# Hybrid scan-convolution, windowed attention and mixture-of-experts block over sixteen images

A Trainium2 kernel in raw Bass, and a series of changes to it. Each change is traced through the code, then its result is given.

The kernel takes sixteen images through a group norm with a scan-based mixing stage, windowed attention and a four-expert feed-forward stage. Each engine has its own instruction stream: the tensor engine fills `PSUM` banks, the scalar and vector engines empty them, the pool engine does powers, products and copies, and DMAs move rows and images. A loop of `B - 1` trips runs `attention(i)` and `experts(i)`, while on the tensor, scalar and vector engines `conv_first(i + 1)` and `conv_second(i + 1)` are generators stepped between their instructions; image 0 has a prologue and image 15 an epilogue. Ordering between engines is by semaphores that only count up, and `at(name, i, k)` gives the threshold `i * PER[name] + k`.

## The inputs

The reference program's inputs, by name, type and shape:

~~~text
x: float32 [16, 192, 32, 32]
L0_conv_row_a_logit: float32 [16]
L0_conv_row_U: float32 [16, 8]
L0_conv_row_V: float32 [16, 8]
L0_conv_row_Win: float32 [16, 192]
L0_conv_row_bin: float32 [16]
L0_conv_row_Wg: float32 [16, 192]
L0_conv_row_bg: float32 [16]
L0_conv_row_Wout: float32 [192, 16]
L0_conv_row_bout: float32 [192]
L0_conv_row_Wskip: float32 [192, 192]
L0_conv_row_bskip: float32 [192]
L0_conv_col_a_logit: float32 [16]
L0_conv_col_U: float32 [16, 8]
L0_conv_col_V: float32 [16, 8]
L0_conv_col_Win: float32 [16, 192]
L0_conv_col_bin: float32 [16]
L0_conv_col_Wg: float32 [16, 192]
L0_conv_col_bg: float32 [16]
L0_conv_col_Wout: float32 [192, 16]
L0_conv_col_bout: float32 [192]
L0_conv_col_Wskip: float32 [192, 192]
L0_conv_col_bskip: float32 [192]
L0_conv_g1_w: float32 [32, 192]
L0_conv_g1_b: float32 [32]
L0_conv_g2_w: float32 [192, 32]
L0_conv_g2_b: float32 [192]
L0_conv_norm_w: float32 [192]
L0_conv_norm_b: float32 [192]
L1_attn_Wq: float32 [192, 192]
L1_attn_bq: float32 [192]
L1_attn_Wk: float32 [192, 192]
L1_attn_bk: float32 [192]
L1_attn_Wv: float32 [192, 192]
L1_attn_bv: float32 [192]
L1_attn_Wo: float32 [192, 192]
L1_attn_bo: float32 [192]
L1_ffn_gate_w: float32 [192, 4]
L1_ffn_gate_b: float32 [4]
L1_ffn_w1: float32 [4, 192, 768]
L1_ffn_b1: float32 [4, 768]
L1_ffn_w2: float32 [4, 768, 192]
L1_ffn_b2: float32 [4, 192]
~~~

## The kernel

This version passes the check below. Parts that the changes do not touch are left out, as marked.

~~~python
from contextlib import ExitStack
import concourse.bass as bass
from concourse import mybir
F32 = mybir.dt.float32
F16 = mybir.dt.float16
BF16 = mybir.dt.bfloat16
ALU = mybir.AluOpType
ACT = mybir.ActivationFunctionType
AX = mybir.AxisListType
B, C, GH, GW = 16, 192, 32, 32
T = GH * GW
NT = T // 128
NP = NT // 2
HC = C // 2
S = 16
KP, KC = 128 // S, GW // (128 // S)
HEADS, HD = 6, 32
HH = HEADS // 2
PAD = 16
QB = 93
NB = (T - 1) // QB
KW = QB + 2 * PAD
KS = KW + 1
QS = QB + 1
E, HID = 4, 768
HK = HID // 128
NH = 512
NHALF = T // NH
GROUP = C // 32
NCHUNK = NHALF * E * HK
LINKS_FIRST, LINKS = 14, 44
X_UP, W_UP, H_UP = 1024.0, 64.0, 8.0
NEG = -1e30
PER = dict(
    x_loaded=16, gn_channel=1, gn_mean=1, gn_spread=1, gn_var=1, gn_eps=1, gn_rstd=1, xg_ready=2, xs_ready=2,
    proj_done=1, tanh_done=1, gu_ready=2, gu_moved=16 * 2 * KP, scan_done=1, hs_copied=1, hs_moved=16 * 2 * KP,
    hs_permuted=1, hs_placed=16, xgT_done=NP, h1_read=NP, mixln_eps=1, mixln_rstd=1, h1_pre=1,
    h1_gelu=1, h1T_done=1, h1T_copied=1, mix_done=NP, mix_tanh=NP, mixed=NP,
    ln1_eps=1, ln1_rstd=1, xn1_ready=2, xn1T_done=1, win_act=1, win_dve=1, piece_done=18, piece_act=9, piece_dve=9,
    score_done=2 * NB, max_done=2 * NB, exp_done=2 * NB, pT_done=2 * NB, pT_copied=2 * NB, pv_done=NB,
    o_normed=NB, cls_weight=1, cls_exp=1, cls_coef=1, cls_mult=1, cls_sum=1, oT_done=6, oT_copied=6,
    wo_done=NP, x2_ready=NP, ln2_eps=1, ln2_rstd=1, xn2_ready=1, xn2T_done=1, xh_ready=2, xl_ready=2,
    route_done=1, route_shift=1, route_exp=1, gates_ready=1,
    ffn1_done=NCHUNK, gelu_done=NCHUNK, hh_ready=NCHUNK, hl_ready=NCHUNK, ffn2_chunk=NCHUNK,
    ffn_added=NHALF * E, out_stored=32,
)
def window_view(t, offset, dims):
    base = t[:]
    return bass.AP(tensor=base.tensor, offset=base.offset + offset, ap=[[base.ap[0][0], dims[0]]] + dims[1:])
def hybrid_kernel(nc, x, proj_w, y_wa, y_wb, y_scale, eye, gavg, cavg, norm_w, norm_b, g1_wT, g1_b, g2_wT, bias_row,
                  scan_v, scan_u, scan_a, wq, wk, wv, wo, bq, bk, bv, mask, w1a, w1b, w2, b1, gate_wa, gate_wb,
                  gate_b, before, after, out, powers):
    ctx = ExitStack()
    with ctx:
        def sb(name, shape, dt=F32):
            return ctx.enter_context(nc.sbuf_tensor(name, shape, dt))
        def sem(name):
            return ctx.enter_context(nc.semaphore(name))
        EYE = sb("EYE", [128, 128])
        EYEB = sb("EYEB", [QS, QS], BF16)
        GAVG = sb("GAVG", [HC, HC])
        MASKB = sb("MASKB", [QS, 3, HH * KS], BF16)
        PROJ = sb("PROJ", [97, 2, 128])
        WY = sb("WY", [113, 2, C])
# ... lines 65 to 67 left out
        SCAN = sb("SCAN", [128, 2, 2 * KC - 1, 128])
        WQ, WK, WV, WO = (sb(n, [HC, 2, C]) for n in ("WQ", "WK", "WV", "WO"))
        BQ, BQS, BK, BV = (sb(n, [HC, 2]) for n in ("BQ", "BQS", "BK", "BV"))
# ... lines 71 to 78 left out
        GWAH, GWAL, GWB = (sb(n, [128, E], F16) for n in ("GWAH", "GWAL", "GWB"))
        GB = sb("GB", [128, E])
        BEFORE, AFTER = sb("BEFORE", [128, E, E]), sb("AFTER", [128, E, E])
        MHALF = sb("MHALF", [128, 8])
        SPARES = sb("SPARES", [1, 2])
        SPARE, PSPARE = SPARES[:, 0:1], SPARES[:, 1:2]
        XR = sb("XR", [HC, 2, T])
        XG = sb("XG", [113, 2, T])
        XS = sb("XS", [HC, 2, T])
        GST = sb("GST", [HC, 2, 2, 6])
        MV = sb("MV", [HC, 2, 2])
        GM, GD, GV, GR, GR1, GNB = (sb(n, [HC, 2]) for n in ("GM", "GD", "GV", "GR", "GR1", "GNB"))
        TGU = sb("TGU", [128, T])
        TG, GU = TGU[64:128, :], TGU[0:64, :]
        HST = TGU[0:S, :].rearrange("s (w h) -> s w h", w=GW)
        GUP = sb("GUP", [128, 2, KC, GW])
        HSP = sb("HSP", [128, 2, KC, GW])
        TST = sb("TST", [128, NT, 6])
        TMV = sb("TMV", [128, NT, 2])
        TV, TR = sb("TV", [128, NT]), sb("TR", [128, NT])
        H1 = sb("H1", [128, NT, 32])
        H1T = sb("H1T", [128, 2, 128])
        TM = sb("TM", [128, 2 * C])
        EM = sb("EM", [128, 2 * C])
        X1 = sb("X1", [128, NT, C])
        XN = sb("XN", [128, NT, 256])
        X2 = sb("X2", [128, NT, C])
        XW = sb("XW", [HC, 2, NB, KS])
        QT = sb("QT", [HC, 2, NB, QS])
        KBD = sb("KBD", [HC, 2, NB, HH, KS])
        VW = sb("VW", [KS, NB, C])
        NMX = sb("NMX", [QS, NB, 2, HH])
        DEN = sb("DEN", [QS, NB, 2, HH])
        RDEN = sb("RDEN", [QS, NB, 2, HH])
        PS = sb("PS", [QS, 2, HH, KS])
        PT = sb("PT", [KS, 2, HH, QS])
        OS = XW[0:QS].rearrange("p a b k -> p (a b k)")[:, 0:NB * C].rearrange("p (b c) -> p b c", b=NB)
        OT = QT[:].rearrange("p a b q -> p (a b q)")[:, 0:2 * T].rearrange("p (a t) -> p a t", a=2)
        CM = sb("CM", [1, HEADS])
        CW = sb("CW", [1, NB, HEADS])
        CSUM = sb("CSUM", [1, HEADS])
        CP = VW[0:1, :, :]
        CO = sb("CO", [1, C])
        XH = sb("XH", [128, 2, T], F16)
        XL = sb("XL", [128, 2, T], F16)
        SC = sb("SC", [128, NT, E])
        SE = sb("SE", [128, NT, E])
        SM = sb("SM", [128, NT])
        CMPA, CMPB = sb("CMPA", [128, NT, E, E]), sb("CMPB", [128, NT, E, E])
        WIN = sb("WIN", [128, NT, E])
        GATE = sb("GATE", [128, NT, E])
        HF = sb("HF", [128, 2, NH])
        HST2 = HF[0:S].rearrange("s a b -> s (a b)")
        HHI = sb("HHI", [128, 2, NH], F16)
        HLO = sb("HLO", [128, 2, NH], F16)
        PSUM = ctx.enter_context(nc.psum_tensor("PSUM", [128, 8, 512], F32))
        Q = PSUM[:, 0:4, :]
        weights_ready = sem("weights_ready")
        with ExitStack() as setup:
            def ssem(name):
                return setup.enter_context(nc.semaphore(name))
# ... lines 140 to 143 left out
            STG = setup.enter_context(nc.sbuf_tensor("STG", [128, 1, 8], F32))
            Y_A, Y_B = XN[0:113, 0:2, 0:C], XN[0:113, 2:4, 0:C]
            YSC = SM[0:113, 0:1]
            NW, NBI, CAVG = STG[0:HC, 0, 0:2], STG[0:HC, 0, 2:4], XN[0:HC, 4, 0:HC]
            G1W = X1[0:HC, 0, 0:64].rearrange("p (j o) -> p j o", j=2)
            G1N = X1[0:HC, 1, 0:64].rearrange("p (j o) -> p j o", j=2)
            NBB = X1[0:HC, 2:4, 0:128]
            G1B = XN[0:1, 5, 0:32]
            ONE1 = XN[0:1, 5, 32:160]
            PW = OS[0:2 * S, :, :].rearrange("p a b -> p (a b)")[:, 0:32 * 32].rearrange("p (k s) -> p k s", k=32)
            MIR = XG[0:2 * S, :, :].rearrange("p a b -> p (a b)")[:, 0:63 * 32].rearrange("p (k s) -> p k s", k=63)
            SV = GUP[0:S, 0, 0, 0:2 * S]
            SU = GUP[0:S, 0, 1, 0:2 * S]
            SA = GUP[0:2 * S, 0, 2, 0:1]
            SIG = GUP[0:2 * S, 0, 2, 1:2]
            DIA = GUP[0:2 * S, 0, 3, 0:2 * S]
            AT = GUP[0:2 * S, 1, 0, 0:2 * S]
            ROW = XR[0:1, 0:2, :].rearrange("p a b -> p (a b)")[:, 0:6 * C]
            ROWR = XS[0:1, 0:2, :].rearrange("p a b -> p (a b)")[:, 0:6 * C]
            ROWP = QT[0:1, :, :, :].rearrange("p a b c -> p (a b c)")[:, 0:9 * C].bitcast(BF16)
            with nc.Block() as block:
                PIECE = 1536
                STAGE = [X1[:].rearrange("p a b -> p (a b)"), XN[:].rearrange("p a b -> p (a b)")[:, 0:PIECE]]
# ... lines 167 to 186 left out
                def _(sp):
                    for dst, src in small:
                        sp.dma_start(dst, src).then_inc(loaded, 16)
                    sp.wait_ge(rows_split, 1)
                    sp.dma_start(ROWS3[:], ROWP.rearrange("p (k n) -> p k n", k=3)).then_inc(rows_moved, 16)
                    sp.wait_ge(powers_stored, 1)
                    sp.dma_start(powers, MIR).then_inc(scan_loaded, 16)
                    sp.wait_ge(scan_loaded, 16)
                    for kind in range(2):
                        for i in range(KP):
                            src = bass.AP(tensor=powers.tensor,
                                          offset=powers.offset + kind * S * 63 * 32 + kind * S + (31 - 24 - i) * 32,
                                          ap=[[63 * 32, S], [KP * 32, 2 * KC - 1], [32, KP], [1, S]])
                            for d in range(2 * KC - 1):
                                s1 = bass.AP(tensor=powers.tensor, offset=src.offset + d * KP * 32,
                                             ap=[[63 * 32, S], [32, KP], [1, S]])
                                sp.dma_start(SCAN[S * i:S * i + S, kind, d, :].rearrange("p (k s) -> p k s", k=KP), s1
                                             ).then_inc(scan_loaded, 16)
                    sp.wait_ge(setup_done, 1)
                    for n, (_, _, src) in enumerate(pieces):
                        if n >= 2:
                            sp.wait_ge(piece_free, n - 1)
                        sp.dma_start(STAGE[n % 2], src).then_inc(piece_loaded[n % 2], 16)
                    sp.wait_ge(scan_loaded, 16 * (1 + 2 * KP * (2 * KC - 1)))
                    sp.wait_ge(rows_moved, 16)
# ... lines 212 to 215 left out
                    def link(ins):
                        n_dve[0] += 1
                        ins.then_inc(dve_step, 1)
                        dve.wait_ge(dve_step, n_dve[0])
# ... lines 220 to 296 left out
                def _(act):
                    act.wait_ge(loaded, 16 * len(small))
                    act.activation(SIG, SA, ACT.Tanh, scale=0.5).then_inc(act_step, 1)
                @block.tensor
                def _(pe):
                    pe.wait_ge(loaded, 16 * len(small))
                    pe.wait_ge(dve_step, marks["g1"])
                    for j in range(2):
                        mm = pe.matmul(PSUM[0:HC, 0, 0:32], CAVG, G1N[:, j, :], start=(j == 0), stop=(j == 1))
                    mm.then_inc(pe_step, 1)
                    pe.matmul(PSUM[:, 1, 0:32], ONE1, G1B, start=True, stop=False)
                    for j in range(2):
                        mm = pe.matmul(PSUM[:, 1, 0:32], NBB[:, j, :], G1W[:, j, :], start=False, stop=(j == 1))
                    mm.then_inc(pe_step, 1)
                    pe.matmul(PSUM[0:2 * S, 2, 0:2 * S], SV, SU, start=True, stop=True).then_inc(pe_step, 1)
                    m = 1
                    steps = marks["power"]
                    pe.wait_ge(dve_step, steps)
                    while m < 32:
                        pe.transpose(PSUM[0:2 * S, 3, 0:2 * S], PW[:, m, :], EYE[0:2 * S, 0:2 * S]).then_inc(pe_step, 1)
                        steps += 1
                        pe.wait_ge(dve_step, steps)
                        k = min(m, 31 - m)
                        if k:
                            pe.matmul(PSUM[0:2 * S, 4, 0:32 * k], AT, PW[:, 1:1 + k, :], start=True, stop=True
                                      ).then_inc(pe_step, 1)
                            steps += 1
                            pe.wait_ge(dve_step, steps)
                        m *= 2
        s = {n: sem("i_" + n) for n in PER}
        dve_link = sem("dve_link")
        def at(name, i, k):
            return i * PER[name] + k
        def bank(n):
            return PSUM[:, n, :]
        def empty(n):
            for _ in range(n):
                yield
        def step(work):
            next(work, None)
        def windows(copy, j, part, give):
            if part == 0:
                copy(XW[:, j, 1:NB - 1, 0:KW],
                     window_view(PSUM, j * T + QB - PAD + 1, [HC, [QB, NB - 2], [1, KW]]))
                return
            copy(XW[:, j, 0, PAD - 1:KW], window_view(PSUM, j * T, [HC, [1, KW - PAD + 1]]))
            last = (NB - 1) * QB - PAD + 1
            copy(XW[:, j, NB - 1, 0:T - last], window_view(PSUM, j * T + last, [HC, [1, T - last]]))
            copy(XW[:, j, :, KW], window_view(PSUM, j * T, [HC, [0, NB]])).then_inc(give, 1)
        SPANS = [(0, 4), (4, 8), (8, NB)]
        PIECES = 18
        PIECE_SLOT = [18 + (3 * n) // 2 for n in range(PIECES)]
        act_engine = nc.scalar
# ... lines 350 to 382 left out
        OSPANS = [(0, 4), (4, 8), (8, NB)]
# ... lines 384 to 399 left out
        def _(sp):
            with sp.Fori(0, B) as i:
                for kind in range(2):
                    sp.wait_ge(s["gu_ready"], at("gu_ready", i, kind + 1))
                    src = GU[32 * kind:32 * kind + S, :].rearrange("s (c i n) -> s c i n", c=KC, i=KP)
                    for k in range(KP):
                        sp.dma_start(GUP[S * k:S * k + S, kind, :, :], src[:, :, k, :]).then_inc(s["gu_moved"], 16)
                sp.wait_ge(s["hs_copied"], at("hs_copied", i, 1))
                for kind in range(2):
                    dst = (HST.rearrange("s (c i) n -> s c i n", i=KP) if kind == 0 else
                           XG[97:113, 1, :].rearrange("s (c i n) -> s c i n", c=KC, i=KP))
                    for k in range(KP):
                        sp.dma_start(dst[:, :, k, :], HSP[S * k:S * k + S, kind, :, :]).then_inc(s["hs_moved"], 16)
                sp.wait_ge(s["hs_permuted"], at("hs_permuted", i, 1))
                sp.dma_start(XG[97:113, 0, :], HST2).then_inc(s["hs_placed"], 16)
        @block.gpsimd
        def _(pool):
            def rstd(i, dst, src, width, wait, give):
                pool.wait_ge(s[wait], at(wait, i, 1))
                pool.tensor_tensor(dst, src, MHALF[0:dst.shape[0], 0:width], ALU.pow).then_inc(s[give], 1)
            def conv_first(i):
                rstd(i, GR[:], GV[:], 2, "gn_eps", "gn_rstd")
                rstd(i, TR[:], TV[:], NT, "mixln_eps", "mixln_rstd")
                pool.wait_ge(s["hs_moved"], at("hs_moved", i, 16 * 2 * KP))
                pool.tensor_tensor(PSPARE, PSPARE, PSPARE, ALU.mult)
                pool.tensor_copy(HST2.rearrange("s (h w) -> s h w", h=GH), HST.rearrange("s w h -> s h w")
                                 ).then_inc(s["hs_permuted"], 1)
            def attention_rest(i):
                pool.wait_ge(s["cls_coef"], at("cls_coef", i, 1))
                pool.tensor_tensor(CP.rearrange("p b (h d) -> p b h d", h=HEADS),
                                   OS[0:1, :, :].rearrange("p b (h d) -> p b h d", h=HEADS),
                                   CW[:].unsqueeze(3).broadcast_to((1, NB, HEADS, HD)), ALU.mult
                                   ).then_inc(s["cls_mult"], 1)
                rstd(i, TR[:], TV[:], NT, "ln2_eps", "ln2_rstd")
            conv_first(0)
            rstd(0, TR[:], TV[:], NT, "ln1_eps", "ln1_rstd")
            with pool.Fori(0, B - 1) as i:
                conv_first(i + 1)
                attention_rest(i)
                rstd(i + 1, TR[:], TV[:], NT, "ln1_eps", "ln1_rstd")
            attention_rest(B - 1)
        @block.scalar
        def _(act):
            def load(i):
                act.wait_ge(s["xs_ready"], at("xs_ready", i, 0))
                act.dma_start(XR[:], x[bass.ds(i, 1)].rearrange("o p j t -> (o p) j t")).then_inc(s["x_loaded"], 16)
            def conv_first(i):
                yield from empty(9)
                act.wait_ge(s["proj_done"], at("proj_done", i, 1))
                act.activation(TG.rearrange("p (a b) -> p a b", a=2), PSUM[64:128, 6:8, :], ACT.Tanh, scale=0.5
                               ).then_inc(s["tanh_done"], 1)
                yield from empty(8)
                act.wait_ge(s["scan_done"], at("scan_done", i, 1))
                act.activation(HSP[:].rearrange("p a b c -> p (a b c)"), PSUM[:, 6, 0:2 * KC * GW], ACT.Copy
                               ).then_inc(s["hs_copied"], 1)
                yield
            def conv_second(i):
                act.wait_ge(s["hs_placed"], at("hs_placed", i, 16))
                act.wait_ge(s["h1_pre"], at("h1_pre", i, 1))
                act.activation(H1[:], H1[:], ACT.Gelu).then_inc(s["h1_gelu"], 1)
                yield
                yield
                act.wait_ge(s["h1T_done"], at("h1T_done", i, 1))
                act.activation(H1T[:].rearrange("p a b -> p (a b)"), PSUM[:, 2, 0:256], ACT.Copy
                               ).then_inc(s["h1T_copied"], 1)
                yield
                for tp in range(NP):
                    act.wait_ge(s["mix_done"], at("mix_done", i, tp + 1))
                    if tp:
                        act.wait_ge(s["mixed"], at("mixed", i, tp))
                    act.activation(TM[:], PSUM[:, 0, 0:2 * C], ACT.Tanh, scale=0.5).then_inc(s["mix_tanh"], 1)
                    yield from empty(2)
                yield from empty(5)
                act.wait_ge(s["xn1T_done"], at("xn1T_done", i, 1))
                windows(act.copy, 0, 0, s["win_act"])
                yield
                windows(act.copy, 0, 1, s["win_act"])
                yield
                for slot in range(PIECE_SLOT[0], PIECE_SLOT[-1] + 1):
                    if slot in PIECE_SLOT and PIECE_SLOT.index(slot) % 2 == 0:
                        n = PIECE_SLOT.index(slot)
                        act.wait_ge(s["piece_done"], at("piece_done", i, n + 1))
                        evacuate_piece(act, n, s["piece_act"])
                    yield
            def attention(i, side):
                for n in range(2 * NB + 2):
                    if n < 2 * NB:
                        b, oh = n // 2, n % 2
                        act.wait_ge(s["max_done"], at("max_done", i, n + 1))
                        if n >= 2:
                            act.wait_ge(s["pT_done"], at("pT_done", i, n - 1))
                        for h in range(HH):
                            e = act.activation(PS[:, n % 2, h, :], PSUM[0:QS, n % 2, h * KS:(h + 1) * KS], ACT.Exp,
                                               bias=NMX[:, b, oh, h:h + 1], accum_out=DEN[:, b, oh, h:h + 1])
                        e.then_inc(s["exp_done"], 1)
                    step(side)
                act.wait_ge(s["cls_weight"], at("cls_weight", i, 1))
                act.activation(CW[:], CW[:], ACT.Exp).then_inc(s["cls_exp"], 1)
                for n in range(6):
                    if n % 2 == 0:
                        evacuate_oT(act, n, i)
                act.wait_ge(s["xn2T_done"], at("xn2T_done", i, 1))
                for a in range(2):
                    act.activation(XH[:, a, :].rearrange("p (a b) -> p a b", a=2), PSUM[:, 2 * a:2 * a + 2, :],
                                   ACT.Copy, scale=X_UP).then_inc(s["xh_ready"], 1)
                act.wait_ge(s["route_shift"], at("route_shift", i, 1))
                act.activation(SE[:], SC[:], ACT.Exp).then_inc(s["route_exp"], 1)
            def store(i, half):
                act.wait_ge(s["ffn_added"], at("ffn_added", i, E * (half + 1)))
                tiles = slice(NT // 2 * half, NT // 2 * (half + 1))
                act.dma_start(out[bass.ds(i, 1)].rearrange("o p t c -> (o p) t c")[:, tiles, :], X2[:, tiles, :]
                              ).then_inc(s["out_stored"], 16)
            def experts(i, side):
                for n in range(NCHUNK):
                    ek = n % (E * HK)
                    act.wait_ge(s["ffn1_done"], at("ffn1_done", i, n + 1))
                    if n >= 2:
                        act.wait_ge(s["hl_ready"], at("hl_ready", i, n - 1))
                    act.activation(HF[:, n % 2, :], PSUM[:, 4 + n % 2, :], ACT.Gelu, scale=1 / (X_UP * W_UP),
                                   bias=B1[:, ek:ek + 1]).then_inc(s["gelu_done"], 1)
                    if n == NCHUNK // 2 + 4:
                        store(i, 0)
                    step(side)
                store(i, 1)
            load(0)
            for _ in conv_first(0):
                pass
            for _ in conv_second(0):
                pass
            with act.Fori(0, B - 1) as i:
                load(i + 1)
                attention(i, conv_first(i + 1))
                side = conv_second(i + 1)
                step(side)
                experts(i, side)
            attention(B - 1, iter(()))
            experts(B - 1, iter(()))
            act.wait_ge(s["out_stored"], 32 * B)
        links, link_base = [0], [0]
        @block.vector
        def _(dve):
            def link(ins):
                links[0] += 1
                ins.then_inc(dve_link, 1)
                dve.wait_ge(dve_link, link_base[0] + links[0])
            def norm_stats(i, src, eps, eps_sem):
                for t in range(NT):
                    last = dve.bn_stats(TST[:, t, :], src[:, t, :])
                link(last)
                aggregate(eps, eps_sem)
            def aggregate(eps, eps_sem):
                dve.memset(SPARE, 0.0)
                for t in range(NT):
                    last = dve.bn_aggr(TMV[:, t, :], TST[:, t, :])
                link(last)
                dve.tensor_scalar(TV[:], TMV[:, :, 1], eps, None, ALU.add).then_inc(s[eps_sem], 1)
            def norm_tokens(src, tiles, c0, dst0):
                for t in tiles:
                    last = dve.tensor_scalar(XN[:, t, dst0:dst0 + C - c0], src[:, t, c0:C], TMV[:, t, 0:1],
                                             TR[:, t:t + 1], ALU.subtract, ALU.mult)
                return last
            def conv_first(i):
                yield from empty(2)
# ... lines 563 to 566 left out
                link(last)
                dve.memset(SPARE, 0.0)
                for j in range(2):
                    last = dve.bn_aggr(MV[:, j, :], GST[:, j, :, :].rearrange("p a b -> p (a b)"))
                last.then_inc(s["gn_channel"], 1)
                yield
                dve.wait_ge(s["gn_channel"], at("gn_channel", i, 1))
                dve.wait_ge(s["gn_mean"], at("gn_mean", i, 1))
                link(dve.tensor_copy(GM[:], PSUM[0:HC, 6, 0:2]))
                link(dve.tensor_tensor(GD[:], MV[:, :, 0], GM[:], ALU.subtract))
                link(dve.tensor_tensor(GD[:], GD[:], GD[:], ALU.mult))
                dve.tensor_tensor(GD[:], GD[:], MV[:, :, 1], ALU.add).then_inc(s["gn_spread"], 1)
                yield
                dve.wait_ge(s["gn_var"], at("gn_var", i, 1))
                dve.tensor_scalar(GV[:], PSUM[0:HC, 6, 2:4], 1e-5, None, ALU.add).then_inc(s["gn_eps"], 1)
                yield
                dve.wait_ge(s["gn_rstd"], at("gn_rstd", i, 1))
                link(dve.scalar_tensor_tensor(GNB[:], GM[:], -1.0, GR[:], ALU.mult, ALU.mult))
                link(dve.tensor_scalar(GR1[:], GR[:], 1.0, None, ALU.add))
                dve.wait_ge(s["mix_done"], at("mix_done", i, 0))
                for j in range(2):
                    dve.tensor_scalar(XG[0:HC, j, :], XR[:, j, :], GM[:, j:j + 1], GR[:, j:j + 1], ALU.subtract,
                                      ALU.mult).then_inc(s["xg_ready"], 1)
                    yield
                for j in range(2):
                    dve.tensor_scalar(XS[:, j, :], XR[:, j, :], GR1[:, j:j + 1], GNB[:, j:j + 1], ALU.mult,
                                      ALU.add).then_inc(s["xs_ready"], 1)
                    yield
                yield
                dve.wait_ge(s["tanh_done"], at("tanh_done", i, 1))
                dve.scalar_tensor_tensor(GU[0:S, :].rearrange("p (w h) -> p h w", w=GW),
                                         TG[0:S, :].rearrange("p (h w) -> p h w", w=GW), 1.0,
                                         PSUM[0:S, 6:8, :].rearrange("p a (h w) -> p (a h) w", w=GW),
                                         ALU.add, ALU.mult).then_inc(s["gu_ready"], 1)
                yield
                dve.scalar_tensor_tensor(GU[32:32 + S, :].rearrange("p (a b) -> p a b", a=2),
                                         TG[32:32 + S, :].rearrange("p (a b) -> p a b", a=2), 1.0,
                                         PSUM[32:32 + S, 6:8, :],
                                         ALU.add, ALU.mult).then_inc(s["gu_ready"], 1)
# ... lines 606 to 654 left out
            def attention(i, side):
# ... lines 656 to 678 left out
                    if n >= 4 and n % 2 == 0:
                        normalize((n - 4) // 2)
                    step(side)
                normalize(NB - 1)
                nm = NMX[0:1].rearrange("p b a h -> p b (a h)")
                link(dve.tensor_reduce(CM[:], NMX[0:1].rearrange("p b a h -> p (a h) b"), AX.X, ALU.min))
                dve.scalar_tensor_tensor(CW[:], nm, -1.0, CM[:].unsqueeze(1).broadcast_to((1, NB, HEADS)), ALU.mult,
                                         ALU.add).then_inc(s["cls_weight"], 1)
                dve.wait_ge(s["cls_exp"], at("cls_exp", i, 1))
                link(dve.tensor_tensor(CW[:], CW[:], DEN[0:1].rearrange("p b a h -> p b (a h)"), ALU.mult))
                link(dve.tensor_reduce(CSUM[:], CW[:].rearrange("p b h -> p h b"), AX.X, ALU.add))
                link(dve.reciprocal(CSUM[:], CSUM[:]))
                dve.tensor_tensor(CW[:], CW[:], CSUM[:].unsqueeze(1).broadcast_to((1, NB, HEADS)), ALU.mult
                                  ).then_inc(s["cls_coef"], 1)
                dve.wait_ge(s["cls_mult"], at("cls_mult", i, 1))
                dve.tensor_reduce(CO[:], CP.rearrange("p b c -> p c b"), AX.X, ALU.add).then_inc(s["cls_sum"], 1)
                for n in range(6):
                    if n % 2:
                        evacuate_oT(dve, n, i)
                dve.wait_ge(s["out_stored"], at("out_stored", i, 0))
                for tp in range(NP):
                    dve.wait_ge(s["wo_done"], at("wo_done", i, tp + 1))
                    pair = slice(2 * tp, 2 * tp + 2)
                    dve.tensor_tensor(X2[:, pair, :].rearrange("p a b -> p (a b)"),
                                      X1[:, pair, :].rearrange("p a b -> p (a b)"),
                                      PSUM[:, 4 + tp % 2, 0:2 * C], ALU.add).then_inc(s["x2_ready"], 1)
                dve.wait_ge(s["x2_ready"], at("x2_ready", i, NP))
                norm_stats(i, X2, 1e-5, "ln2_eps")
                dve.wait_ge(s["ln2_rstd"], at("ln2_rstd", i, 1))
                norm_tokens(X2, range(NT), 0, 0)
                norm_tokens(X2, range(NT), 128, C).then_inc(s["xn2_ready"], 1)
                for a in range(2):
                    dve.wait_ge(s["xh_ready"], at("xh_ready", i, a + 1))
                    dve.scalar_tensor_tensor(XL[:, a, :].rearrange("p (a b) -> p a b", a=2),
                                             PSUM[:, 2 * a:2 * a + 2, :], X_UP,
                                             XH[:, a, :].rearrange("p (a b) -> p a b", a=2), ALU.mult, ALU.subtract
                                             ).then_inc(s["xl_ready"], 1)
                dve.wait_ge(s["route_done"], at("route_done", i, 1))
                gb = GB[:].unsqueeze(1).broadcast_to((128, NT, E))
# ... lines 718 to 743 left out
            def experts(i, side):
                def split(n):
                    dve.wait_ge(s["gelu_done"], at("gelu_done", i, n + 1))
                    if n >= 2:
                        dve.wait_ge(s["ffn2_chunk"], at("ffn2_chunk", i, n - 1))
                    dve.tensor_scalar(HHI[:, n % 2, :], HF[:, n % 2, :], H_UP, None, ALU.mult
                                      ).then_inc(s["hh_ready"], 1)
                    dve.wait_ge(s["hh_ready"], at("hh_ready", i, n + 1))
                    dve.scalar_tensor_tensor(HLO[:, n % 2, :], HF[:, n % 2, :], H_UP, HHI[:, n % 2, :], ALU.mult,
                                             ALU.subtract).then_inc(s["hl_ready"], 1)
                def add_expert(g):
                    half, e = divmod(g, E)
                    dve.wait_ge(s["ffn2_chunk"], at("ffn2_chunk", i, (g + 1) * HK))
                    if g:
                        dve.wait_ge(s["ffn_added"], at("ffn_added", i, g))
                    else:
                        dve.wait_ge(s["gates_ready"], at("gates_ready", i, 1))
                    for q in range(4):
                        t = 4 * half + q
                        last = dve.scalar_tensor_tensor(X2[:, t, :], PSUM[:, 6 + q // 2, (q % 2) * C:(q % 2 + 1) * C],
                                                        GATE[:, t, e:e + 1], X2[:, t, :], ALU.mult, ALU.add)
                    last.then_inc(s["ffn_added"], 1)
                for n in range(NCHUNK):
                    if n > 1 and n % HK == 1:
                        add_expert(n // HK - 1)
                    split(n)
                    if n == 2:
                        gates(i)
                    step(side)
                add_expert(NHALF * E - 1)
            for _ in conv_first(0):
                pass
            for _ in conv_second(0):
                pass
            assert links[0] == LINKS_FIRST, links[0]
            with dve.Fori(0, B - 1) as i:
                links[0], link_base[0] = 0, LINKS_FIRST + i * LINKS
                attention(i, conv_first(i + 1))
                experts(i, conv_second(i + 1))
                assert links[0] == LINKS, links[0]
            links[0], link_base[0] = 0, LINKS_FIRST + (B - 1) * LINKS
            attention(B - 1, iter(()))
            experts(B - 1, iter(()))
        @block.tensor
        def _(pe):
            def conv_first(i):
                yield from empty(3)
                pe.wait_ge(s["gn_channel"], at("gn_channel", i, 1))
                pe.matmul(PSUM[0:HC, 6, 0:2], GAVG[:], MV[:, :, 0], start=True, stop=True).then_inc(s["gn_mean"], 1)
                yield
# ... lines 794 to 832 left out
            def conv_second(i):
# ... lines 834 to 845 left out
                pe.wait_ge(s["hs_placed"], at("hs_placed", i, 16))
                pe.wait_ge(s["xs_ready"], at("xs_ready", i, 2))
                for tp in range(NP):
                    if tp:
                        pe.wait_ge(s["mixed"], at("mixed", i, tp))
                    for t in range(2):
# ... lines 852 to 859 left out
                        for j in range(2):
                            mm = pe.transpose(PSUM[:, 3, t * C + j * HC:t * C + (j + 1) * HC], XS[:, j, tok],
                                              EYE[0:HC, 0:HC])
                    mm.then_inc(s["mix_done"], 1)
                    yield from empty(2)
                yield from empty(2)
# ... lines 866 to 882 left out
            def project(i, n):
# ... lines 884 to 887 left out
                if n < 12:
                    W = WQ if n < 6 else WK
                    oh, (b0, b1) = (n % 6) // 3, SPANS[n % 3]
                    keys = slice(PAD, PAD + QB) if n < 6 else slice(0, KS)
                    width = (b1 - b0) * (QB if n < 6 else KS)
                    for j in range(2):
                        mm = pe.matmul(PSUM[0:HC, n % 4, 0:width], W[:, j, oh * HC:(oh + 1) * HC],
                                       XW[:, j, b0:b1, keys], start=(j == 0), stop=(j == 1))
                    if n < 6 and n % 3 == 2:
                        for j in range(2):
                            mm = pe.matmul(PSUM[0:HC, n % 4, 400:401], W[:, j, oh * HC:(oh + 1) * HC],
                                           XW[:, j, 0, KW:KS], start=(j == 0), stop=(j == 1))
                else:
                    for b in range(2 * (n - 12), min(2 * (n - 12) + 2, NB)):
                        for j in range(2):
                            mm = pe.matmul(PSUM[0:KS, n % 4, (b % 2) * C:(b % 2 + 1) * C], XW[:, j, b, :],
                                           WV[:, j, :], start=(j == 0), stop=(j == 1))
                mm.then_inc(s["piece_done"], 1)
            def attention(i, side):
                pe.wait_ge(s["piece_act"], at("piece_act", i, PIECES // 2))
                pe.wait_ge(s["piece_dve"], at("piece_dve", i, PIECES // 2))
                pe.wait_ge(s["gelu_done"], at("gelu_done", i, 0))
                pe.wait_ge(s["ffn_added"], at("ffn_added", i, 0))
                def scores(n):
                    b, oh = n // 2, n % 2
                    if n >= 2:
                        pe.wait_ge(s["exp_done"], at("exp_done", i, n - 1))
                    pe.matmul(PSUM[0:QS, n % 2, 0:HH * KS], QT[:, oh, b, :],
                              KBD[:, oh, b, :, :].rearrange("p h k -> p (h k)"), start=True, stop=False)
                    v = 0 if b == 0 else 2 if b == NB - 1 else 1
                    pe.matmul(PSUM[0:QS, n % 2, 0:HH * KS], EYEB[:], MASKB[:, v, :], start=False, stop=True
                              ).then_inc(s["score_done"], 1)
                def turn(n):
                    pe.wait_ge(s["exp_done"], at("exp_done", i, n + 1))
                    if n >= 2:
                        pe.wait_ge(s["pT_copied"], at("pT_copied", i, n - 1))
                    for h in range(HH):
                        mm = pe.transpose(PSUM[0:KS, 2 + n % 2, h * QS:(h + 1) * QS], PS[:, n % 2, h, :],
                                          EYE[0:QS, 0:QS])
                    mm.then_inc(s["pT_done"], 1)
                def values(n):
                    b, oh = n // 2, n % 2
# ... lines 930 to 988 left out
            def experts(i, side):
                def ffn1(n):
                    half, ek = divmod(n, E * HK)
                    tok = slice(half * NH, (half + 1) * NH)
                    w = slice(ek * 128, (ek + 1) * 128)
                    if n >= 2:
                        pe.wait_ge(s["gelu_done"], at("gelu_done", i, n - 1))
                    dst = bank(4 + n % 2)
                    pe.matmul(dst, W1AH[:, w], XH[:, 0, tok], start=True, stop=False)
                    pe.matmul(dst, W1AH[:, w], XL[:, 0, tok], start=False, stop=False)
                    pe.matmul(dst, W1AL[:, w], XH[:, 0, tok], start=False, stop=False)
                    pe.matmul(dst, W1B[:, w], XH[:, 1, tok], start=False, stop=False)
                    pe.matmul(dst, W1B[:, w], XL[:, 1, tok], start=False, stop=True).then_inc(s["ffn1_done"], 1)
                def ffn2(n):
                    g, k = divmod(n, HK)
                    e = g % E
                    if k == 0 and g:
                        pe.wait_ge(s["ffn_added"], at("ffn_added", i, g))
                    pe.wait_ge(s["hh_ready"], at("hh_ready", i, n + 1))
                    pe.wait_ge(s["hl_ready"], at("hl_ready", i, n + 1))
                    for q in range(4):
                        dst = PSUM[:, 6 + q // 2, (q % 2) * C:(q % 2 + 1) * C]
                        tok = slice(q * 128, (q + 1) * 128)
                        if k == 0:
                            pe.matmul(dst, ONES3[:], ROWS3[:, (2 + e) * C:(3 + e) * C], start=(q % 2 == 0), stop=False,
                                      skip_group_check=True)
                        pe.matmul(dst, HHI[:, n % 2, tok], W2H[:, e * HK + k, :], start=False, stop=False,
                                  skip_group_check=True)
                        pe.matmul(dst, HHI[:, n % 2, tok], W2L[:, e * HK + k, :], start=False, stop=False,
                                  skip_group_check=True)
                        mm = pe.matmul(dst, HLO[:, n % 2, tok], W2H[:, e * HK + k, :], start=False,
                                       stop=(k == HK - 1), skip_group_check=True)
                    mm.then_inc(s["ffn2_chunk"], 1)
                for n in range(NCHUNK + 1):
                    if n < NCHUNK:
                        ffn1(n)
                    step(side)
                    if n >= 1:
                        ffn2(n - 1)
            for _ in conv_first(0):
                pass
            for _ in conv_second(0):
                pass
            with pe.Fori(0, B - 1) as i:
                attention(i, conv_first(i + 1))
                side = conv_second(i + 1)
                step(side)
                experts(i, side)
            attention(B - 1, iter(()))
            experts(B - 1, iter(()))
def kernel(**inputs):
    import numpy as np
    import concourse.bacc as bacc
    from concourse.bass_utils import run_bass_kernel_spmd as run
    a = {k: np.asarray(v) for k, v in inputs.items()}
    r = {k[len("L0_conv_row_"):]: v for k, v in a.items() if k.startswith("L0_conv_row_")}
    c = {k[len("L0_conv_col_"):]: v for k, v in a.items() if k.startswith("L0_conv_col_")}
    f = np.float32
    def halves(w):
        return np.ascontiguousarray(w.reshape(2, HC, -1).transpose(1, 0, 2))
    def vec(v):
        return np.ascontiguousarray(v.reshape(2, HC).T)
    proj = np.zeros((97, 2, 128), f)
    for k, (w, bb) in enumerate(((r["Win"], r["bin"]), (c["Win"], c["bin"]), (r["Wg"], r["bg"]), (c["Wg"], c["bg"]))):
# ... lines 1053 to 1062 left out
    R = r["U"].shape[1]
# ... lines 1064 to 1083 left out
    ins = dict(
# ... lines 1085 to 1094 left out
        w1a=np.ascontiguousarray(w1t[0:128]), w1b=np.ascontiguousarray(np.tile(w1t[128:], (2, 1))),
# ... lines 1096 to 1098 left out
        gate_wb=np.ascontiguousarray(np.tile(a["L1_ffn_gate_w"][128:], (2, 1))),
        gate_b=np.ascontiguousarray(np.tile(a["L1_ffn_gate_b"][None], (128, 1))),
# ... lines 1101 to 1104 left out
    aps = {k: nc.dram_tensor("in_" + k, v.shape, mybir.dt.from_np(v.dtype), kind="ExternalInput").ap()
           for k, v in ins.items()}
    out = nc.dram_tensor("out_dram", (B, 128, NT, C), F32, kind="ExternalOutput").ap()
    powers = nc.dram_tensor("powers", (2 * S, 63, 2 * S), F32, kind="Internal").ap()
    hybrid_kernel(nc, **aps, out=out, powers=powers)
    res = run(nc, [{"in_" + k: v for k, v in ins.items()}], core_ids=[0])
    got = res.results[0]["out_dram"]
    return np.ascontiguousarray(got.transpose(0, 3, 2, 1)).reshape(B, C, GH, GW)
~~~

## The check

Each version is built for the chip and then run in the instruction-level simulator with its race detector on. The run must end, and the outputs must be finite and agree with the reference within bounds. A version can fail by a data race (a PSUM bank conflict among them), a semaphore race, a deadlock, NaN or inf, wrong values, a read of memory that it has not written, or a refusal by the build. The simulator fills memory that was never written with NaN and refuses most reads of bytes that still belong to an earlier tile.

## Change 1, to the kernel above

~~~diff
--- before.py
+++ after.py
@@ -906,8 +906,6 @@
             def attention(i, side):
                 pe.wait_ge(s["piece_act"], at("piece_act", i, PIECES // 2))
                 pe.wait_ge(s["piece_dve"], at("piece_dve", i, PIECES // 2))
-                pe.wait_ge(s["gelu_done"], at("gelu_done", i, 0))
-                pe.wait_ge(s["ffn_added"], at("ffn_added", i, 0))
                 def scores(n):
                     b, oh = n // 2, n % 2
                     if n >= 2:
@@ -1025,6 +1023,8 @@
                     step(side)
                     if n >= 1:
                         ffn2(n - 1)
+                pe.wait_ge(s["gelu_done"], at("gelu_done", i, NCHUNK))
+                pe.wait_ge(s["ffn_added"], at("ffn_added", i, NHALF * E))
             for _ in conv_first(0):
                 pass
             for _ in conv_second(0):
~~~

The tensor engine's waits on `gelu_done` and `ffn_added` move from the start of `attention(i)`, with counts for the previous pass, to the end of `experts(i)`, with that pass's full counts. Two things are to be checked: whether `gelu_done` and `ffn_added` can reach those counts without later tensor-engine work, and whether every `PSUM` write after `experts` stays behind the last reads of banks 4 to 7.

The scalar engine raises `gelu_done` once per chunk and the vector engine raises `ffn_added` once per `add_expert`, so a pass gives `NCHUNK` = 48 and `NHALF * E` = 8. When the tensor engine meets the new waits it has issued `ffn1(0)` to `ffn1(47)`, `ffn2(0)` to `ffn2(47)` and every `step(side)` of the pass; `side` is not stepped again. What stood next was only the `piece_act` and `piece_dve` waits of the following `attention`. No matmul lies between the old and new places, and both counts arrive without one.

Banks 4 and 5 are last read by the `ACT.Gelu` activations of chunks 46 and 47. Banks 6 and 7 are last read by the four `scalar_tensor_tensor` of the eighth `add_expert`, whose last one increments. The PSUM page of the Trainium skill calls the vector queue strict FIFO, so that count covers all four. Thresholds `i * 48 + 48` and `i * 8 + 8` equal the old ones at `i + 1`. Before `attention(0)` the old thresholds were 0 and held nothing, so every later `PSUM` write stays ordered.

Verdict: it passes the check.

Result: the version passed the check.

## Change 2, on top of change 1

~~~diff
--- before.py
+++ after.py
@@ -42,7 +42,7 @@
     wo_done=NP, x2_ready=NP, ln2_eps=1, ln2_rstd=1, xn2_ready=1, xn2T_done=1, xh_ready=2, xl_ready=2,
     route_done=1, route_shift=1, route_exp=1, gates_ready=1,
     ffn1_done=NCHUNK, gelu_done=NCHUNK, hh_ready=NCHUNK, hl_ready=NCHUNK, ffn2_chunk=NCHUNK,
-    ffn_added=NHALF * E, out_stored=32,
+    ffn_added=NHALF * E, x2_free=32,
 )
 def window_view(t, offset, dims):
     base = t[:]
@@ -327,6 +327,8 @@
         dve_link = sem("dve_link")
         def at(name, i, k):
             return i * PER[name] + k
+        def first(i):
+            return isinstance(i, int)
         def bank(n):
             return PSUM[:, n, :]
         def empty(n):
@@ -441,7 +443,8 @@
         @block.scalar
         def _(act):
             def load(i):
-                act.wait_ge(s["xs_ready"], at("xs_ready", i, 0))
+                if not first(i):
+                    act.wait_ge(s["xs_ready"], at("xs_ready", i, 0))
                 act.dma_start(XR[:], x[bass.ds(i, 1)].rearrange("o p j t -> (o p) j t")).then_inc(s["x_loaded"], 16)
             def conv_first(i):
                 yield from empty(9)
@@ -508,7 +511,7 @@
                 act.wait_ge(s["ffn_added"], at("ffn_added", i, E * (half + 1)))
                 tiles = slice(NT // 2 * half, NT // 2 * (half + 1))
                 act.dma_start(out[bass.ds(i, 1)].rearrange("o p t c -> (o p) t c")[:, tiles, :], X2[:, tiles, :]
-                              ).then_inc(s["out_stored"], 16)
+                              ).then_inc(s["x2_free"], 16)
             def experts(i, side):
                 for n in range(NCHUNK):
                     ek = n % (E * HK)
@@ -534,7 +537,7 @@
                 experts(i, side)
             attention(B - 1, iter(()))
             experts(B - 1, iter(()))
-            act.wait_ge(s["out_stored"], 32 * B)
+            act.wait_ge(s["x2_free"], at("x2_free", B, 1))
         links, link_base = [0], [0]
         @block.vector
         def _(dve):
@@ -583,7 +586,8 @@
                 dve.wait_ge(s["gn_rstd"], at("gn_rstd", i, 1))
                 link(dve.scalar_tensor_tensor(GNB[:], GM[:], -1.0, GR[:], ALU.mult, ALU.mult))
                 link(dve.tensor_scalar(GR1[:], GR[:], 1.0, None, ALU.add))
-                dve.wait_ge(s["mix_done"], at("mix_done", i, 0))
+                if not first(i):
+                    dve.wait_ge(s["mix_done"], at("mix_done", i, 0))
                 for j in range(2):
                     dve.tensor_scalar(XG[0:HC, j, :], XR[:, j, :], GM[:, j:j + 1], GR[:, j:j + 1], ALU.subtract,
                                       ALU.mult).then_inc(s["xg_ready"], 1)
@@ -695,7 +699,7 @@
                 for n in range(6):
                     if n % 2:
                         evacuate_oT(dve, n, i)
-                dve.wait_ge(s["out_stored"], at("out_stored", i, 0))
+                dve.wait_ge(s["x2_free"], at("x2_free", i, 1))
                 for tp in range(NP):
                     dve.wait_ge(s["wo_done"], at("wo_done", i, tp + 1))
                     pair = slice(2 * tp, 2 * tp + 2)
@@ -771,6 +775,7 @@
                         gates(i)
                     step(side)
                 add_expert(NHALF * E - 1)
+            dve.memset(SPARE, 0.0).then_inc(s["x2_free"], 1)
             for _ in conv_first(0):
                 pass
             for _ in conv_second(0):
~~~

The semaphore `out_stored` becomes `x2_free`, which starts with one count from a vector `memset` and is waited on one higher, and two waits are skipped for image 0. Two things are to be checked: whether `x2_free` may take both the `memset`'s count and the stores' counts and reaches `at("x2_free", i, 1)` only after both earlier stores of `X2`, and whether the skipped `xs_ready` and `mix_done` waits order nothing.

`x2_free` takes 1 from the single `memset` and 16 from each of two stores per image. Before image `i` stores anything it can hold at most `32 * i + 1`, which is `at("x2_free", i, 1)`. `store` of image `i` waits for `ffn_added`, raised by `add_expert` behind this wait in the vector stream, so no later store can fill the count. The DMA page of the Trainium skill asks for a semaphore that is zero at first DMA use and waited on in sixteens. Here it stands at 1 and every threshold carries the same 1, so only whole stores satisfy it. `attention(0)` waits for the 1 before any store exists, and the final `at("x2_free", B, 1)` is 513, the full sum.

For image 0, `at("xs_ready", 0, 0)` and `at("mix_done", 0, 0)` are both 0, and a count that only rises from zero meets that always. `load` and `conv_first` receive a Python int only as 0; a `Fori` body is traced once with a loop value. The skipped waits ordered nothing, and later images keep theirs.

Verdict: it passes the check.

Result: the version passed the check.

## Change 3, on top of change 2

~~~diff
--- before.py
+++ after.py
@@ -911,6 +911,8 @@
             def attention(i, side):
                 pe.wait_ge(s["piece_act"], at("piece_act", i, PIECES // 2))
                 pe.wait_ge(s["piece_dve"], at("piece_dve", i, PIECES // 2))
+                pe.wait_ge(s["gelu_done"], at("gelu_done", i, 0))
+                pe.wait_ge(s["ffn_added"], at("ffn_added", i, 0))
                 def scores(n):
                     b, oh = n // 2, n % 2
                     if n >= 2:
@@ -1028,8 +1030,6 @@
                     step(side)
                     if n >= 1:
                         ffn2(n - 1)
-                pe.wait_ge(s["gelu_done"], at("gelu_done", i, NCHUNK))
-                pe.wait_ge(s["ffn_added"], at("ffn_added", i, NHALF * E))
             for _ in conv_first(0):
                 pass
             for _ in conv_second(0):
~~~

The tensor engine's waits on `gelu_done` and `ffn_added` return from the end of `experts(i)` to the start of `attention(i)`, counting the passes before `i`. Two things are to be checked: whether no tensor-engine write to `PSUM` banks 4 to 7 comes between the last `ffn2` of `experts` and those waits, and whether their count of zero in the first pass builds and is met at once.

After `ffn2(47)` the loop over `NCHUNK + 1` = 49 values ends, `experts` returns and the trip closes. The next tensor-engine lines are the four waits at the head of `attention`: `piece_act`, `piece_dve`, `gelu_done`, `ffn_added`. `side` is not stepped in between, and the new `conv_first` generator is stepped only inside `attention`, after them. So no matmul stands in the gap. At index `i` the thresholds are `i * 48` and `i * 8`, the full totals of `i` passes: every `ACT.Gelu` read of banks 4 and 5, and every `add_expert` read of banks 6 and 7, where the last of four operations increments in a strict FIFO vector queue. After `experts(B - 1)` the tensor engine writes nothing more.

The first pass has a loop value of 0, and `i * PER[name] + k` yields 0 for both, through the same expression that gives 9 for `piece_act`. Both semaphores start at zero and only rise, so the waits are met on arrival. No expert read precedes that pass, and `attention(B - 1)` gets the constants 720 and 120.

Verdict: it passes the check.

Result: the version passed the check.
